# A change to a kernel

A Trainium2 kernel in Tile for eight cores. Each change is traced through the code before it is run; then its result is given, and at the end why.

## The inputs

From the reference program:

~~~python
kernel_name = 'mk_adaln_d1_jaxref_r8_c0fe92'
~~~

The reference program's inputs, by name, type and shape, before any split over the cores:

~~~text
L0_attn_hidden_states: bfloat16 [1, 2048, 512]
L0_attn_W_in: bfloat16 [2048, 512]
L0_attn_conv_w: bfloat16 [1024, 4]
L0_attn_conv_b: bfloat16 [1024]
L0_attn_Wx: bfloat16 [64, 1024]
L0_attn_dt_ln_w: bfloat16 [32]
L0_attn_b_ln_w: bfloat16 [16]
L0_attn_c_ln_w: bfloat16 [16]
L0_attn_Wdt: bfloat16 [1024, 32]
L0_attn_dt_bias: bfloat16 [1024]
L0_attn_A: bfloat16 [1024, 16]
L0_attn_D_param: bfloat16 [1024]
L0_attn_W_out: bfloat16 [512, 1024]
L0_ffn_W: bfloat16 [512, 512]
L0_ffn_b: bfloat16 [512]
L0_ffn_A: bfloat16 [512, 32]
L0_ffn_Bmat: bfloat16 [32, 512]
L0_ffn_LiMEs: bfloat16 [8, 32]
L0_c: bfloat16 [1, 512]
L0_wmod: bfloat16 [512, 3072]
~~~

## The kernel

This version passes the check below. Parts that the changes do not touch are left out, as marked.

~~~python
from concourse import mybir
import concourse.bass as bass
from concourse.libnrt import CoreAddress
from concourse.replica_groups import get_dma_mask_from_physical, logical_to_physical_core_id
AF = mybir.ActivationFunctionType
OP = mybir.AluOpType
AX = mybir.AxisListType
ET = mybir.EngineType
BF = mybir.dt.bfloat16
F32 = mybir.dt.float32
# ... lines 11 to 17 stand in the diff
        "L0_attn_conv_w": (SHARD, None),
        "L0_attn_conv_b": (SHARD,),
        "L0_attn_Wx": (None, SHARD),
        "L0_attn_Wdt": (SHARD, None),
# ... lines 22 to 24 left out
        "L0_attn_W_out": (SHARD, None),
        "L0_ffn_W": (SHARD, None),
        "L0_ffn_b": (SHARD,),
        "L0_ffn_Bmat": (None, SHARD),
    }
def kernel(tc, ins, outs):
    nc = tc.nc
    G = [list(range(8))]
    x = ins["L0_attn_hidden_states"]
    out = outs[0]
    pid = nc.partition_id()
    from contextlib import ExitStack
    with ExitStack() as es:
        cp = es.enter_context(tc.sbuf_pool(name="const", bufs=1))
        wk = es.enter_context(tc.sbuf_pool(name="work", bufs=2))
        big = es.enter_context(tc.sbuf_pool(name="big", bufs=1))
        rg = es.enter_context(tc.sbuf_pool(name="ring", bufs=3))
        ps = es.enter_context(tc.psum_pool(name="ps", bufs=3))
        psw = es.enter_context(tc.psum_pool(name="psw", bufs=2))
        psx = es.enter_context(tc.psum_pool(name="psx", bufs=1))
        psy = es.enter_context(tc.psum_pool(name="psy", bufs=1))
        es.enter_context(tc.manual_schedule(engines={ET.PE, ET.Activation, ET.DVE, ET.Pool, ET.SP}))
        def row(ap1d):
            return ap1d.unsqueeze(0)
        def col(ap1d):
            return ap1d.unsqueeze(1)
        cpx = es.enter_context(tc.sbuf_pool(name="xch", bufs=1))
        moda = cpx.tile([128, 8, 2], F32, name="moda")
        hfall = big.tile([128, N * 514], BF, name="hfall", tag="hs")
        hf = []
        hf2 = big.tile([128, 4096], BF, name="hf2")
        for c, (base, T) in enumerate(CHUNKS):
            v = hf2[:] if c == 2 else hfall[:, base * 4:(base + T) * 4]
            hf.append(v.rearrange("p (r k a t) -> p r k a t", r=8, k=4, a=2))
        rps = [cpx.tile([64, 8, T // 8], BF, name=f"rp{c}") for c, (b_, T) in enumerate(CHUNKS)]
        bcd = [nc.dram_tensor(f"bcd{c}", [64, 2, 8, T // 16], BF) for c, (b_, T) in enumerate(CHUNKS)]
        dts = [cpx.tile([32, 2, 8, T // 16], BF, name=f"dt{c}") for c, (b_, T) in enumerate(CHUNKS)]
        plA = cpx.tile([128, 8, 512], BF, name="plA")
        plB = cpx.tile([128, 8, 424], BF, name="plB")
        yrs = [cpx.tile([128, 8, 128], BF, name=f"yr{g}") for g in range(2)]
# ... lines 65 to 68 left out
        dsts += [[plA[:]], [yrs[0][:]], [yrs[1][:]], [mr[:]], [plB[:]]]
        XMOD, XH, XA, XN, XW, XY, XM = 0, (1, 2, 3), (4, 6, 8), (5, 7, 9), (10, 14), (11, 12), 13
        cm = tc.collective(replica_groups=G, shared_outs=[d for l in dsts for d in l], sems=len(dsts))
        cc = cm.__enter__()
        def xsend(i, *sends):
            inc = 0
            for dst, src, kw in sends:
# ... lines 76 to 82 stand in the diff
            nc.sync.dma_start(out=xt[g][off:off + To, :], in_=x[0, bass.ds(pid * To + base, To), :])
        cT = cp.tile([128, 4], BF, name="cT")
        nc.scalar.dma_start(out=cT[:], in_=ins["L0_c"][0, :].rearrange("(k p) -> p k", p=128))
        wm = ins["L0_wmod"].rearrange("(k p) m -> p k m", p=128)
        wmc = cp.tile([128, 2, 4, 128], BF, name="wmc")
        for j in range(2):
            nc.scalar.dma_start(out=wmc[:, j, :, :], in_=wm[:, :, bass.ds(pid * 128 + 1536 * j, 128)])
        W_in = ins["L0_attn_W_in"]
        wnat = cp.tile([128, 2, H], BF, name="wnat")
        for j in range(2):
            nc.sync.dma_start(out=wnat[:, j, :], in_=W_in[bass.ds(pid * DC + D * j, DC), :])
# ... lines 94 to 99 left out
        small = cp.tile([128, 4 + 1 + 1 + N], BF, name="small")
        nc.sync.dma_start(out=small[:, 0:4], in_=ins["L0_attn_conv_w"][:, :])
        nc.sync.dma_start(out=small[:, 4:5], in_=col(ins["L0_attn_conv_b"][:]))
        wx = cp.tile([64, DC], BF, name="wx")
        nc.sync.dma_start(out=wx[:], in_=ins["L0_attn_Wx"][:, :])
        nc.sync.dma_start(out=small[:, 5:6], in_=col(ins["L0_attn_D_param"][:]))
        nc.sync.dma_start(out=small[:, 6:6 + N], in_=ins["L0_attn_A"][:, :])
        wdt = cp.tile([128, R], BF, name="wdt")
        nc.sync.dma_start(out=wdt[:], in_=ins["L0_attn_Wdt"][:, :])
        dtb = cp.tile([1, DC], BF, name="dtb")
        nc.sync.dma_start(out=dtb[:], in_=row(ins["L0_attn_dt_bias"][:]))
        lnw = cp.tile([64, 1], BF, name="lnw")
# ... lines 112 to 118 stand in the diff
        nc.gpsimd.memset(blk[0:32, 0:32], 1.0 / 32)
        nc.gpsimd.memset(blk[0:32, 32:64], 0.0)
        nc.gpsimd.memset(blk[32:64, 0:32], 0.0)
        nc.gpsimd.affine_select(out=blk[32:64, 32:48], in_=blk[32:64, 32:48], compare_op=OP.is_ge, fill=0.0,
# ... lines 123 to 125 left out
        def ln_stats(src):
            st = wk.tile([128, 6], F32, name="bnst")
            nc.vector.bn_stats(st[:], src[:])
# ... lines 129 to 131 left out
            nc.vector.tensor_scalar(rs[:], mv[:, 1:2], 1e-5, None, OP.add)
            nc.gpsimd.tensor_tensor(rs[:], rs[:], mhalf[:, 0:1], OP.pow)
            return mv, rs
        def ln_apply(src, mv, rs, nb=1):
            xn = wk.tile([128, H], BF, name="xn")
            w = H // nb
            for b in range(nb):
                nc.vector.tensor_scalar(xn[:, b * w:(b + 1) * w], src[:, b * w:(b + 1) * w], mv[:, 0:1], rs[:],
                                        OP.subtract, OP.mult)
            return xn
        def transpose4(xn):
            p = ps.tile([128, 4, 128], BF, tag="m", name="ptr")
            for k in range(4):
                nc.tensor.transpose(p[:, k, :], xn[:, k * 128:(k + 1) * 128], ident[:])
            return p
# ... lines 147 to 152 stand in the diff
        nc.vector.memset(eps6[:], 1e-6)
        eps5 = cp.tile([128, 1], F32, name="eps5")
# ... lines 155 to 161 stand in the diff
            off = own[c][1]
            ho = wk.tile([128, 4, 2, To // 2], BF, name=f"ho{c}", bufs=1)
            nc.vector.tensor_copy(ho[:], p[:, :, off:off + To].rearrange("p k (t a) -> p k a t", a=2))
            return ho
        def hf_view(c, k):
            return hf[c][:, :, k, :, :].rearrange("p r a t -> p a r t")
        def h_send(c, ho):
            xsend(XH[c], (hf[c], ho[:], dict(repeat="R p k a t -> S p R k a t")))
        def warm(n):
            pwm = psw.tile([128, 512], F32, name="w")
            for i in range(n):
                nc.tensor.matmul(pwm[:], ident[:], ones[:], start=True, stop=True)
        warm(7)
# ... lines 175 to 178 left out
        pmod = ps.tile([128, 2], F32, tag="m", name="pmod")
# ... lines 180 to 184 left out
        xsend(XMOD, (moda[:], mown[:], dict(repeat="R p e -> S p R e")))
        warm(2)
        xn0 = ln_apply(xt[0], *st0)
        p0 = transpose4(xn0)
        ho0 = hf_out(0, p0)
        h_send(0, ho0)
# ... lines 191 to 205 stand in the diff
        for k in range(4):
            nc.vector.tensor_scalar(wT[:, 0, k, :], wTr[:, 0, k, :], ca1[:, k:k + 1], None, OP.mult)
        sab = cp.tile([128, 2, 4], BF, name="sab")
        nc.vector.tensor_copy(sab[:, 0, :], moda[:, 0:4, 0])
        nc.vector.tensor_tensor(sab[:, 1, :], moda[:, 0:4, 0], sab[:, 0, :], OP.subtract)
        bu = cp.tile([128, 2], F32, name="bu")
        def w_bias(j):
            pbu = ps.tile([128, 1], F32, tag="m", name="pbu")
            for i in range(8):
                nc.tensor.matmul(pbu[:], wTr[:, j, i % 4, :], sab[:, i // 4, i % 4:i % 4 + 1],
                                 start=(i == 0), stop=(i == 7))
            nc.vector.tensor_copy(bu[:, j:j + 1], pbu[:])
        p1 = transpose4(xn1)
        pwx = ps.tile([128, 64], BF, tag="m", name="ptr")
# ... lines 220 to 227 stand in the diff
        dconv = cp.tile([128, 4, 128], BF, name="dconv")
        for k in range(4):
            nc.gpsimd.tensor_scalar(dconv[:, k, :], identf[:], smf[:, k:k + 1], None, OP.mult)
        h_send(2, ho2)
        Af = smf[:, 6:6 + N]
# ... lines 233 to 302 stand in the diff
                          dict(rearrange="R p a S t -> S p R a t")))
        praws, sqs, pmss, rss, nrms = {}, {}, {}, {}, {}
        def ssm_sum(c):
            To = CHUNKS[c][1] // 8
            praws[c] = ps.tile([64, To], F32, tag="m", name="praw")
            for r in range(8):
                nc.tensor.matmul(praws[c][:], ident[0:64, 0:64], rps[c][:, r, :], start=(r == 0), stop=(r == 7))
        def ssm_raw(c):
            To = CHUNKS[c][1] // 8
            raw = wk.tile([64, To], F32, name=f"raw{c}", bufs=1)
            nc.vector.tensor_copy(raw[:], praws[c][:])
            praws[c] = raw
        def ssm_sq(c):
            sqs[c] = wk.tile([64, CHUNKS[c][1] // 8], BF, name=f"sq{c}", bufs=1)
            nc.scalar.activation(sqs[c][:], praws[c][:], AF.Square)
        def ssm_ms(c):
            To = CHUNKS[c][1] // 8
            pmss[c] = ps.tile([64, To], F32, tag="m", name="pms")
            nc.tensor.matmul(pmss[c][:], blk[:], sqs[c][:], start=True, stop=True)
        def ssm_rs(c):
            rss[c] = wk.tile([64, CHUNKS[c][1] // 8], F32, name=f"rs{c}", bufs=1)
            nc.scalar.activation(rss[c][:], pmss[c][:], AF.Ln, bias=eps6[:])
            nc.scalar.activation(rss[c][:], rss[c][:], AF.Exp, scale=-0.5)
        def ssm_nrm(c):
            nrms[c] = wk.tile([64, CHUNKS[c][1] // 8], BF, name=f"nrm{c}", bufs=1)
            nc.vector.scalar_tensor_tensor(out=nrms[c][:], in0=praws[c][:], scalar=lnwf[:], in1=rss[c][:],
                                           op0=OP.mult, op1=OP.mult)
        def ag_send(c):
            nv = nrms[c][:].rearrange("p (a t) -> p a t", a=2)
            kw = dict(repeat="R p a t -> S p a R t")
            xsend(XN[c], (bcd[c][:, :, :, :], nv, kw), (dts[c][:], nv[0:32], kw))
        deltas, dus, dss = {}, {}, {}
        def alloc_delta(c):
            T = CHUNKS[c][1]
            deltas[c] = big.tile([128, T], F32, name="delta", bufs=2)
            dus[c] = big.tile([128, T], BF, name="du", bufs=2)
# ... lines 339 to 363 stand in the diff
            nc.gpsimd.tensor_tensor(dss[c][:], deltas[c][:, 0:T // 2], deltas[c][:, T // 2:T], OP.add)
        steps = []
        for c, (base, T) in enumerate(CHUNKS):
            w = 1024 // T
# ... lines 368 to 374 stand in the diff
            c, n, w = steps[s]
            T = CHUNKS[c][1]
            t = rg.tile([128, w, T], BF, name=nm, bufs=bufs)
            nc.sync.dma_start(out=t[:], in_=bass.AP(bcd[c], (r0 + n) * T, [[0, 128], [T, w], [1, T]]))
            return t
        def A_b(s):
            bt_[s] = load_row(s, 32, "Bt", 4)
        def A_c(s):
            ct_[s] = load_row(s, 48, "Ct", 6)
        def A_bc(c):
            T = CHUNKS[c][1]
            bt = wk.tile([16, T // 2], BF, name="bt16", bufs=1)
            ct = wk.tile([16, T // 2], BF, name="ct16", bufs=1)
            nc.sync.dma_start(out=bt[:], in_=bass.AP(bcd[c], 32 * T, [[T, 16], [1, T // 2]]))
            nc.sync.dma_start(out=ct[:], in_=bass.AP(bcd[c], 48 * T, [[T, 16], [1, T // 2]]))
            btct[c] = (bt, ct)
        def B_exp(s):
            c, n, w = steps[s]
            T = CHUNKS[c][1]
            aeos[s] = rg.tile([128, w, T], BF, name="aeo", bufs=5)
            Ps[s] = rg.tile([128, w, T // 2], F32, name="P", bufs=4)
            for i in range(w):
                nc.scalar.activation(aeos[s][:, i, :], deltas[c][:], AF.Exp, scale=Af[:, n + i:n + i + 1])
            for i in range(w):
                nc.scalar.activation(Ps[s][:, i, :], dss[c][:], AF.Exp, scale=Af[:, n + i:n + i + 1])
        def C_b(s):
            c, n, w = steps[s]
            T = CHUNKS[c][1]
            bs[s] = rg.tile([128, w, T], BF, name="b", bufs=3)
            nc.vector.tensor_tensor(bs[s][:], dus[c][:].unsqueeze(1).to_broadcast([128, w, T]), bt_[s][:],
                                    OP.mult)
        def C_w(s):
            c, n, w = steps[s]
            T = CHUNKS[c][1]
            Tp = T // 2
            w2 = rg.tile([128, w, Tp], BF, name="w2", bufs=2)
            nc.vector.tensor_tensor(w2[:], aeos[s][:, :, Tp:T], bs[s][:, :, 0:Tp], OP.mult)
            ws[s] = psw.tile([128, w, Tp], F32, name="w")
            nc.tensor.matmul(ws[s][:], ident[:], bs[s][:, :, Tp:T], start=True, stop=False)
            nc.tensor.matmul(ws[s][:], ident[:], w2[:], start=False, stop=True)
        Sc = {}
        def D_scan(s):
            c, n, w = steps[s]
            Tp = CHUNKS[c][1] // 2
# ... lines 419 to 426 left out
            S = Sc[c]
# ... lines 428 to 430 left out
        def E_q(s):
            c, n, w = steps[s]
            Tp = CHUNKS[c][1] // 2
            qs[s] = rg.tile([128, w, Tp], BF, name="q", bufs=4)
            nc.vector.tensor_tensor(qs[s][:], aeos[s][:, :, 0:Tp], Sc[c][:, n:n + w, 0:Tp], OP.mult)
        def F_sc(s, eng):
            c, n, w = steps[s]
            T = CHUNKS[c][1]
            Tp = T // 2
            scs[s] = rg.tile([128, w, Tp], BF, name="sc", bufs=4)
            eng.tensor_tensor(scs[s][:], Sc[c][:, n:n + w, 1:Tp + 1], ct_[s][:, :, Tp:T], OP.mult)
        def F_qc(s, eng):
            c, n, w = steps[s]
            Tp = CHUNKS[c][1] // 2
            qcs[s] = rg.tile([128, w, Tp], BF, name="qc", bufs=4)
            eng.tensor_tensor(qcs[s][:], qs[s][:], ct_[s][:, :, 0:Tp], OP.mult)
        ys = {}
        dcbs = {}
        def cb_pre(c):
            Tp = CHUNKS[c][1] // 2
# ... lines 451 to 456 left out
        def cb_post(c):
            Tp = CHUNKS[c][1] // 2
            dcb = wk.tile([128, Tp], BF, name="dcb", bufs=1)
            nc.vector.tensor_tensor(dcb[:], dcbs[c][:], dus[c][:, 0:Tp], OP.mult)
            dcbs[c] = dcb
        def y_init(c):
            Tp = CHUNKS[c][1] // 2
            ys[c] = [psy.tile([128, Tp], F32, name=f"y{a}") for a in range(2)]
            for a in range(2):
                nc.tensor.matmul(ys[c][a][:], dD[:], us[c][:, a, :], start=True, stop=False)
            nc.tensor.matmul(ys[c][0][:], ident[:], dcbs[c][:], start=False, stop=False)
        def G_y(s):
            c, n, w = steps[s]
            for a, t in ((1, scs[s]), (0, qcs[s])):
                for i in range(w):
                    nc.tensor.matmul(ys[c][a][:], ident[:], t[:, i, :], start=False, stop=(n + i == N - 1))
        y2 = [big.tile([128, 1024], BF, name=f"y2_{g}", tag=f"y2_{g}") for g in range(2)]
        def y_out(c):
            base, T = CHUNKS[c]
            Tp = T // 2
            g, o = (0, base) if c < 2 else (1, 0)
            for a in ((0, 1) if c < 2 else (1, 0)):
                nc.vector.tensor_tensor(y2[g][:, o:o + T].rearrange("p (t a) -> p a t", a=2)[:, a, :], ys[c][a][:],
                                        gs_[c][:, a * Tp:(a + 1) * Tp], OP.mult)
        tw = {}
        pl = cp.tile([128, 936], BF, name="pl")
        nc.gpsimd.memset(pl[:, 800:936], 0.0)
        wk_bm = cp.tile([R, 64], F32, name="bmh")
# ... lines 485 to 491 stand in the diff
            tw["srep"] = srep
        def w_gate2():
            p = psw.tile([128, 2, 64], F32, tag="w", name="pg")
            for k in range(8):
                nc.tensor.matmul(p[:], tw["srep"][:, k, :], wmr[:, k % 4, :, :], start=(k == 0), stop=(k == 7))
            tw["pg"] = p
        def w_gate3():
            p = tw["pg"]
            pgs = wk.tile([128, 2, 64], F32, name="pgs", bufs=1)
            nc.vector.tensor_copy(pgs[:], p[:])
            sg = wk.tile([128, 2, 64], F32, name="gsg", bufs=1)
            nc.vector.tensor_scalar(sg[:], pgs[:], 0.0, 2.0, OP.is_ge, OP.mult)
            mag = wk.tile([128, 2, 64], F32, name="gmag", bufs=1)
            nc.vector.scalar_tensor_tensor(out=mag[:], in0=pgs[:], scalar=-1.0, in1=pgs[:], op0=OP.mult, op1=OP.max)
            nc.vector.tensor_scalar(mag[:], mag[:], 0.25, None, OP.max)
            go = wk.tile([128, 2, 64], F32, name="go", bufs=1)
            nc.vector.scalar_tensor_tensor(out=go[:], in0=sg[:], scalar=-1.0, in1=mag[:], op0=OP.add, op1=OP.mult)
            tw["go"] = go
# ... lines 510 to 516 stand in the diff
        def w_evict1():
            nc.vector.tensor_tensor(pl[:, 0:512].rearrange("p (k o) -> p k o", k=8), tw["p1"][:],
                                    tw["go"][:, 0:1, :].to_broadcast([128, 8, 64]), OP.mult)
        def w_trans2():
            p = psw.tile([128, 5, 64], BF, tag="w", name="ptr")
            for k in range(4):
                nc.tensor.transpose(p[:, k, :], wf_n[:, k * 128:(k + 1) * 128], ident[0:64, 0:64])
            nc.tensor.transpose(p[0:R, 4, 0:8], li[:], ident[0:8, 0:8])
            tw["p2"] = p
        def w_evict2():
            go, p = tw["go"], tw["p2"]
            nc.vector.tensor_tensor(pl[:, 512:768].rearrange("p (k o) -> p k o", k=4), p[:, 0:4, :],
                                    go[:, 1:2, :].to_broadcast([128, 4, 64]), OP.mult)
# ... lines 530 to 535 stand in the diff
            nc.gpsimd.tensor_copy(pl[0:1, 928:936], bro[:, 0:8])
        def w_send(i):
            if i == 0:
                xsend(XW[0], (plA[:], pl[:, 0:512], dict(repeat="R p f -> S p R f")))
            else:
                xsend(XW[1], (plB[:], pl[:, 512:936], dict(repeat="R p f -> S p R f")))
# ... lines 542 to 545 left out
        bms = plB[0:R, :, 352:416]
        brow8 = plB[0:1, 0, 416:424]
        x1s = [cp.tile([128, H], F32, name=f"x1_{g}") for g in range(2)]
        zts = [cp.tile([R, 128], BF, name=f"zt_{g}") for g in range(2)]
        mx = cp.tile([128, 2], F32, name="mx")
# ... lines 551 to 560 stand in the diff
                nc.tensor.matmul(tt[g]["X"][:], ident[:], xt[g][:], start=True, stop=False)
            for r in range(lo, hi):
                nc.tensor.matmul(tt[g]["X"][:], yrs[g][:, r, :], woT[:, r, :, :], start=False, stop=(r == 7))
        def t_ln1(g):
            X = tt[g]["X"]
            st = wk.tile([128, 6], F32, name="bnst")
            nc.vector.bn_stats(st[:], X[:])
            mv = wk.tile([128, 2], F32, name="bnmv")
            nc.vector.bn_aggr(mv[:], st[:])
# ... lines 570 to 576 stand in the diff
            pt = []
            for h in range(2):
                p = ps.tile([128, 2, 128], BF, tag="m", name="ptr")
# ... lines 580 to 582 left out
            tt[g]["pt"] = pt
        def t_mod(g):
            pt = tt[g]["pt"]
            hT = [wk.tile([128, 128], BF, name=f"hT{g}_{k}", bufs=1) for k in range(4)]
            for k in range(4):
                if g == 0 or k < 2:
                    nc.scalar.activation(hT[k][:], pt[k], AF.Identity, scale=tw["cb"][:, k:k + 1],
                                         bias=moda[:, k, 1:2])
                else:
# ... lines 592 to 597 stand in the diff
            for k in range(4):
                nc.tensor.matmul(pz[:], fa[:, k, :], hT[k][:], start=(k == 0), stop=(k == 3))
            pa = ps.tile([64, 16], F32, tag="m", name="pa")
# ... lines 601 to 603 left out
            nc.tensor.matmul(pa[:, 0:8], ones[0:1, 0:64], brow8, start=False, stop=True)
            tt[g]["pa"] = pa
            nc.scalar.copy(zts[g][:], pz[:])
        def t_anchor(g):
            pa = tt[g]["pa"]
            nc.tensor.matmul(pa[:, 8:16], zts[g][:].rearrange("p (t a) -> p a t", a=2)[:, 1, :], tw["liT"][:],
                             start=True, stop=True)
            nc.vector.tensor_reduce(mx[64 * g:64 * g + 64, :], pa[:].rearrange("p (s e) -> p s e", s=2), axis=AX.X,
                                    op=OP.max, apply_absolute_value=True)
            nc.vector.tensor_copy(hsl[64 * g:64 * g + 64, :], pa[:])
        def t_h(g, lo=0, hi=5):
            hT = tt[g]["hT"]
            if lo == 0:
                tt[g]["F"] = (psx if g == 0 else psw).tile([128, 512], F32, name=("x" if g == 0 else "w"))
            for k in range(lo, min(hi, 4)):
                nc.tensor.matmul(tt[g]["F"][:], hT[k][:], wfT[:, k, :, :], start=(k == 0), stop=False)
# ... lines 620 to 686 stand in the diff
        def at(s, f, *a):
            bg[s].append(lambda: f(*a))
# ... lines 689 to 736 stand in the diff
            at(s0 + 1, cb_post, c)
# ... lines 738 to 781 stand in the diff
        t_send(1)
        warm(4)
        t_oproj(1, 0, 8)
        t_ln1(1)
        t_ln2(1)
        t_mod(1)
        t_z(1)
        t_anchor(1)
        xsend(XM, (mr[:], mx[:], dict(repeat="R p e -> S p R e")))
        cm.__exit__(None, None, None)
        of = big.tile([128, 2, 8, H], BF, name="of", tag="hs")
# ... lines 793 to 796 left out
        t_h(1, 0, 2)
        gm = wk.tile([128, 2], F32, name="gm")
        nc.vector.tensor_reduce(gm[:], mr[:].rearrange("p r e -> p e r"), axis=AX.X, op=OP.max)
        pm = ps.tile([2, 128], F32, tag="m", name="pm")
        nc.tensor.transpose(pm[:], gm[:], identf[:])
        t_h(1, 2, 4)
        m1 = wk.tile([2, 1], F32, name="m1")
        nc.vector.tensor_reduce(m1[:], pm[:], axis=AX.X, op=OP.max)
        md = wk.tile([2, 2], F32, name="md")
        nc.vector.tensor_scalar(md[:], identf[0:2, 0:2], m1[:], None, OP.mult)
        pb = ps.tile([128, 2], F32, tag="m", name="pb")
        nc.tensor.matmul(pb[:], onesf[:], md[:], start=True, stop=True)
        t_h(1, 4, 5)
# ... lines 810 to 854 left out
        def store(g, ranks, src):
            for c, (base, T) in enumerate(CHUNKS):
# ... lines 857 to 860 left out
                dst = out[0, base:base + T, :].rearrange("(r t) h -> t r h", r=8)
                eng = nc.sync if off == 0 else nc.scalar
                eng.dma_start(out=dst[:, ranks[0]:ranks[1], :], in_=src[off:off + To])
        for arm in tc.SwitchCoreId([ET.Pool, ET.SP, ET.Activation]):
            rank = arm.logical % 8
            phys = [logical_to_physical_core_id(arm.logical - rank + r, arm.node_id_4) for r in range(8)]
            if rank:
                to = CoreAddress.from_physical(phys[0])
                for g in range(2):
                    cc2.remote_dma(of[:, g, rank, :], ob[g][:], remote_sem=cc2.sems[2 * g + rank // 4], pid=to.pnc,
# ... lines 871 to 880 left out
~~~

## The check

Each version is built for the chip and then run in the instruction-level simulator with its race detector on. The run must end, and the outputs must be finite and agree with the reference within bounds. A version can fail by a data race, a semaphore race, a deadlock, NaN or inf, wrong values, a read of memory that it has not written, or a refusal by the build. The simulator fills memory that was never written with NaN and refuses most reads of bytes that still belong to an earlier tile. Tile gives a tile its slot at its first write; tiles of one tag take their slots in the order in which the code first writes them, while other ready work may be reordered; a deadlock over slots is found when the kernel is built.

## Change 1, to the kernel above

~~~diff
--- before.py
+++ after.py
@@ -11,7 +11,8 @@
 H, D, N, R, L = 512, 1024, 16, 32, 2048
 NCORE = 8
 DC = D // NCORE
-CHUNKS = [(0, 512), (512, 512), (1024, 1024)]
+CHUNKS = [(0, 256), (256, 768), (1024, 1024)]
+BLK = [256, 384, 512]
 SHARD = ("core_a", "core_b", "hbm")
 def input_shard_spec():
     return {
@@ -76,7 +77,7 @@
                 inc += cc.remote_dma_broadcast_einops(dst, src, remote_sem=cc.sems[i], **kw)
             cc.wait_inc(cc.sems[i], inc, acquire=dsts[i])
         xt = [cp.tile([128, H], BF, name=f"xt{g}") for g in range(2)]
-        own = [(0, 0), (0, 64), (1, 0)]
+        own = [(0, 0), (0, 32), (1, 0)]
         for c, (base, T) in enumerate(CHUNKS):
             To = T // NCORE
             g, off = own[c]
@@ -112,7 +113,7 @@
         nc.gpsimd.dma_start(out=lnw[0:32, :], in_=col(ins["L0_attn_dt_ln_w"][:]))
         nc.gpsimd.dma_start(out=lnw[32:48, :], in_=col(ins["L0_attn_b_ln_w"][:]))
         nc.gpsimd.dma_start(out=lnw[48:64, :], in_=col(ins["L0_attn_c_ln_w"][:]))
-        mhalf = cp.tile([128, 128], F32, name="mhalf")
+        mhalf = cp.tile([128, 1], F32, name="mhalf")
         nc.gpsimd.memset(mhalf[:], -0.5)
         blk = cp.tile([64, 64], BF, name="blk")
         nc.gpsimd.memset(blk[:], 1.0 / 16)
@@ -147,6 +148,22 @@
         nc.scalar.preload_act_table_set("silu_and_others")
         ce = cp.tile([128, 4], F32, name="ce")
         nc.scalar.activation(ce[:], cT[:], AF.Silu)
+        wo_n = cp.tile([64, D], BF, name="wo_n")
+        wf_n = cp.tile([64, H], BF, name="wf_n")
+        wmr = cp.tile([128, 4, 2, 64], BF, name="wmr")
+        fa = cp.tile([128, 4, R], BF, name="fa")
+        bro = cp.tile([1, 64], BF, name="bro")
+        bmo = cp.tile([R, 64], BF, name="bmo")
+        li = cp.tile([8, R], BF, name="li")
+        nc.scalar.dma_start(out=wmr[:, :, 0, :], in_=wm[:, :, bass.ds(pid * 64 + 2 * H, 64)])
+        nc.scalar.dma_start(out=wmr[:, :, 1, :], in_=wm[:, :, bass.ds(pid * 64 + 5 * H, 64)])
+        nc.scalar.dma_start(out=wo_n[:], in_=ins["L0_attn_W_out"][:, :])
+        nc.scalar.dma_start(out=wf_n[:], in_=ins["L0_ffn_W"][:, :])
+        nc.scalar.dma_start(out=li[:], in_=ins["L0_ffn_LiMEs"][:, :])
+        def tail_loads():
+            nc.sync.dma_start(out=fa[:], in_=ins["L0_ffn_A"].rearrange("(k p) d -> p k d", p=128))
+            nc.sync.dma_start(out=bro[:], in_=row(ins["L0_ffn_b"][:]))
+            nc.sync.dma_start(out=bmo[:], in_=ins["L0_ffn_Bmat"][:, :])
         ones = cp.tile([128, 512], BF, name="ones")
         nc.vector.memset(ones[:], 1.0)
         eps6 = cp.tile([64, 1], F32, name="eps6")
@@ -155,7 +172,7 @@
         nc.vector.memset(eps5[:], 1e-5)
         upre = big.tile([128, 2, 2 + L // 2], BF, name="upre")
         nc.vector.memset(upre[:, :, 0:2], 0.0)
-        S_tiles = [hfall[:, 4096:4096 + N * 258].rearrange("p (n t) -> p n t", n=N), big.tile([128, N, 258], BF, name="S1", tag="Sb")]
+        S_tiles = [hfall[:, 4096:4096 + N * 130].rearrange("p (n t) -> p n t", n=N), big.tile([128, N, 386], BF, name="S1", tag="Sb")]
         nc.vector.memset(S_tiles[0][:, :, 0:1], 0.0)
         def hf_out(c, p):
             To = CHUNKS[c][1] // NCORE
@@ -191,15 +208,17 @@
         ho1 = hf_out(1, p0)
         h_send(1, ho1)
         wTr = cp.tile([128, 2, 4, 128], BF, name="wTr")
-        def w_in(j):
+        def w_in(j, copy):
             p = ps.tile([128, 4, 128], BF, tag="m", name="ptr")
             for k in range(4):
                 nc.tensor.transpose(p[:, k, :], wnat[:, j, k * 128:(k + 1) * 128], ident[:])
-            nc.scalar.copy(wTr[:, j, :, :], p[:])
-        w_in(0)
+            copy(wTr[:, j, :, :], p[:])
+        w_in(0, nc.scalar.copy)
         xn1 = ln_apply(xt[1], *st1)
         smf = cp.tile([128, 6 + N], F32, name="smf")
         nc.vector.tensor_copy(smf[:], small[:, 0:6 + N])
+        ncb = cp.tile([128, 1], F32, name="ncb")
+        nc.vector.tensor_scalar(ncb[:], small[:, 4:5], -1.0, None, OP.mult)
         ca1 = cp.tile([128, 4], F32, name="ca1")
         nc.vector.tensor_scalar(ca1[:], moda[:, 4:8, 0], 1.0, None, OP.add)
         wT = cp.tile([128, 2, 4, 128], BF, name="wT")
@@ -220,8 +239,6 @@
         nc.tensor.transpose(pwx[:], wx[:], ident[0:64, 0:64])
         wxT = cp.tile([128, 64], BF, name="wxT")
         nc.scalar.copy(wxT[:], pwx[:])
-        warm(3)
-        w_bias(0)
         ho2 = hf_out(2, p1)
         lnwf = cp.tile([64, 1], F32, name="lnwf")
         nc.vector.tensor_copy(lnwf[:], lnw[:])
@@ -233,70 +250,65 @@
         dD = cp.tile([128, 128], BF, name="dD")
         nc.gpsimd.tensor_scalar(dD[:], identf[:], smf[:, 5:6], None, OP.mult)
         wdtT = cp.tile([R, DC], BF, name="wdtT")
-        wo_n = cp.tile([64, D], BF, name="wo_n")
-        wf_n = cp.tile([64, H], BF, name="wf_n")
-        wmr = cp.tile([128, 4, 2, 64], BF, name="wmr")
-        fa = cp.tile([128, 4, R], BF, name="fa")
-        bro = cp.tile([1, 64], BF, name="bro")
-        bmo = cp.tile([R, 64], BF, name="bmo")
-        li = cp.tile([8, R], BF, name="li")
-        def tail_loads():
-            nc.gpsimd.memset(wmr[:, 0, 0, 0:1], 0.0)
-            nc.sync.dma_start(out=wmr[:, :, 0, :], in_=wm[:, :, bass.ds(pid * 64 + 2 * H, 64)])
-            nc.sync.dma_start(out=wmr[:, :, 1, :], in_=wm[:, :, bass.ds(pid * 64 + 5 * H, 64)])
-            nc.sync.dma_start(out=wo_n[:], in_=ins["L0_attn_W_out"][:, :])
-            nc.sync.dma_start(out=wf_n[:], in_=ins["L0_ffn_W"][:, :])
-            nc.sync.dma_start(out=fa[:], in_=ins["L0_ffn_A"].rearrange("(k p) d -> p k d", p=128))
-            nc.sync.dma_start(out=bro[:], in_=row(ins["L0_ffn_b"][:]))
-            nc.sync.dma_start(out=bmo[:], in_=ins["L0_ffn_Bmat"][:, :])
-            nc.sync.dma_start(out=li[:], in_=ins["L0_ffn_LiMEs"][:, :])
         us = [big.tile([128, 2, T // 2], BF, name=f"u{c}") for c, (b_, T) in enumerate(CHUNKS)]
         gs_ = [big.tile([128, T], BF, name=f"g{c}") for c, (b_, T) in enumerate(CHUNKS)]
         pps = [big.tile([64, T], BF, name=f"pp{c}", tag=("pp" if c < 1 else f"pp{c}")) for c, (b_, T) in enumerate(CHUNKS)]
         def inproj(c, j, b, pool=None):
-            p = psx.tile([128, 512], F32, name="x") if pool is psx else ps.tile([128, 512], F32, tag="m", name="pu")
+            B = BLK[c]
+            p = psx.tile([128, B], F32, name="x") if pool is psx else ps.tile([128, B], F32, tag="m", name="pu")
             for k in range(4):
                 v = hf_view(c, k)
-                if CHUNKS[c][1] > 512:
+                if c:
                     v = v[:, b, :, :]
                 nc.tensor.matmul(p[:], wT[:, j, k, :], v, start=(k == 0), stop=(k == 3))
             return p
         def u_evict(c, b, p, eng="act"):
             base, T = CHUNKS[c]
             Tp, pb = T // 2, base // 2
-            if T == 512:
-                nc.scalar.activation(upre[:, :, 2 + pb:2 + pb + Tp], p[:].rearrange("p (a t) -> p a t", a=2),
-                                     AF.Identity, bias=bu[:, 0:1])
+            if c == 0:
+                dst, src = upre[:, :, 2:2 + Tp], p[:].rearrange("p (a t) -> p a t", a=2)
             else:
-                if eng == "act":
-                    nc.scalar.activation(upre[:, b, 2 + pb:2 + pb + Tp], p[:], AF.Identity, bias=bu[:, 0:1])
-                else:
-                    nc.vector.tensor_scalar(upre[:, b, 2 + pb:2 + pb + Tp], p[:], bu[:, 0:1], None, OP.add)
-        def conv(c, a):
+                dst, src = upre[:, b, 2 + pb:2 + pb + Tp], p[:]
+            if eng == "act":
+                nc.scalar.activation(dst, src, AF.Identity, bias=bu[:, 0:1])
+            else:
+                nc.vector.tensor_scalar(dst, src, bu[:, 0:1], None, OP.add)
+        def conv(c, a, pool=None):
             base, T = CHUNKS[c]
             Tp = T // 2
             q = 2 + base // 2
             E, O = upre[:, 0, :], upre[:, 1, :]
             taps = [[(0, O, -2), (1, E, -1), (2, O, -1), (3, E, 0)],
                     [(0, E, -1), (1, O, -1), (2, E, 0), (3, O, 0)]]
-            p = ps.tile([128, Tp], F32, tag="m", name="pc")
+            p = psx.tile([128, Tp], F32, name="x") if pool is psx else ps.tile([128, Tp], F32, tag="m", name="pc")
             for i, (k, s, d) in enumerate(taps[a]):
                 nc.tensor.matmul(p[:], dconv[:, k, :], s[:, q + d:q + d + Tp], start=(i == 0), stop=(i == 3))
             return p
         def u_silu(c, a, p):
             nc.scalar.activation(us[c][:, a, :], p[:], AF.Silu, bias=smf[:, 4:5])
+        ues = {}
+        def u_exp(c, a, p):
+            ues[a] = wk.tile([128, CHUNKS[c][1] // 2], F32, name="ue", tag="t2k", bufs=3)
+            nc.scalar.activation(ues[a][:], p[:], AF.Exp, scale=-1.0, bias=ncb[:])
+        def u_fin(c, a, p):
+            e = ues[a]
+            nc.vector.tensor_scalar(e[:], e[:], 1e30, 1.0, OP.min, OP.add)
+            nc.vector.reciprocal(e[:], e[:])
+            nc.vector.scalar_tensor_tensor(out=us[c][:, a, :], in0=p[:], scalar=smf[:, 4:5], in1=e[:],
+                                           op0=OP.add, op1=OP.mult)
         def g_silu(c, b, p):
-            nc.scalar.activation(gs_[c][:, b * 512:(b + 1) * 512], p[:], AF.Silu, bias=bu[:, 1:2])
+            B = BLK[c]
+            nc.scalar.activation(gs_[c][:, b * B:(b + 1) * B], p[:], AF.Silu, bias=bu[:, 1:2])
         def ssm_partial(c, eng):
-            T = CHUNKS[c][1]
+            T, B = CHUNKS[c][1], BLK[c]
             uf = us[c][:].rearrange("p a t -> p (a t)")
-            for b in range(T // 512):
-                p = ps.tile([64, 512], F32, tag="m", name="pss")
-                nc.tensor.matmul(p[:], wxT[:], uf[:, b * 512:(b + 1) * 512], start=True, stop=True)
+            for b in range(T // B):
+                p = ps.tile([64, B], F32, tag="m", name="pss")
+                nc.tensor.matmul(p[:], wxT[:], uf[:, b * B:(b + 1) * B], start=True, stop=True)
                 if eng == "act":
-                    nc.scalar.copy(pps[c][:, b * 512:(b + 1) * 512], p[:])
+                    nc.scalar.copy(pps[c][:, b * B:(b + 1) * B], p[:])
                 else:
-                    nc.vector.tensor_copy(pps[c][:, b * 512:(b + 1) * 512], p[:])
+                    nc.vector.tensor_copy(pps[c][:, b * B:(b + 1) * B], p[:])
         def a2a_send(c):
             xsend(XA[c], (rps[c][:].rearrange("p r (a t) -> p r a t", a=2),
                           pps[c][:].rearrange("p (a s t) -> p a s t", a=2, s=8),
@@ -339,25 +351,26 @@
             dss[c] = big.tile([128, T // 2], F32, name="dsum", bufs=2)
         zp_ = {}
         def dt_proj(c, b):
+            B = BLK[c]
             dtf = dts[c][:].rearrange("p a r t -> p (a r t)")
-            p = ps.tile([128, 512], F32, tag="m", name="pz")
-            nc.tensor.matmul(p[:], dtb[:], ones[0:1, :], start=True, stop=False)
-            nc.tensor.matmul(p[:], wdtT[:], dtf[:, b * 512:(b + 1) * 512], start=False, stop=True)
+            p = ps.tile([128, B], F32, tag="m", name="pz")
+            nc.tensor.matmul(p[:], dtb[:], ones[0:1, 0:B], start=True, stop=False)
+            nc.tensor.matmul(p[:], wdtT[:], dtf[:, b * B:(b + 1) * B], start=False, stop=True)
             zp_[c, b] = [p, None]
         def softplus(c, b):
             p = zp_[c, b][0]
-            t = wk.tile([128, 512], F32, name="spt", tag="t2k", bufs=2)
+            t = wk.tile([128, BLK[c]], F32, name="spt", tag="t2k", bufs=3)
             nc.scalar.activation(t[:], p[:], AF.Abs)
             nc.scalar.activation(t[:], t[:], AF.Exp, scale=-1.0)
             nc.scalar.activation(t[:], t[:], AF.Ln, bias=1.0)
             zp_[c, b][1] = t
         def mk_delta(c, b):
             p, t = zp_[c, b]
-            sl = slice(b * 512, (b + 1) * 512)
+            sl = slice(b * BLK[c], (b + 1) * BLK[c])
             nc.vector.scalar_tensor_tensor(out=deltas[c][:, sl], in0=p[:], scalar=0.0, in1=t[:],
                                            op0=OP.max, op1=OP.add)
         def mk_du(c, b, eng):
-            sl = slice(b * 512, (b + 1) * 512)
+            sl = slice(b * BLK[c], (b + 1) * BLK[c])
             eng.tensor_tensor(dus[c][:, sl], deltas[c][:, sl], us[c][:].rearrange("p a t -> p (a t)")[:, sl], OP.mult)
         def mk_ds(c):
             T = CHUNKS[c][1]
@@ -368,7 +381,7 @@
             for n in range(0, N, w):
                 steps.append((c, n, w))
         NS = len(steps)
-        first = [0, 8, 16]
+        first = [0, 4, 20]
         bt_, ct_, aeos, Ps, bs, ws, qs, qcs, scs = {}, {}, {}, {}, {}, {}, {}, {}, {}
         btct = {}
         def load_row(s, r0, nm, bufs):
@@ -485,7 +498,7 @@
         def w_gate1():
             slo = cp.tile([128, 4], F32, name="slo")
             nc.vector.tensor_tensor(slo[:], ce[:], scv[:], OP.subtract)
-            srep = wk.tile([128, 8, 128], BF, name="srep", tag="t2k", bufs=2)
+            srep = wk.tile([128, 8, 128], BF, name="srep", tag="t2k", bufs=3)
             for k in range(4):
                 nc.vector.tensor_scalar(srep[:, k, :], ones[:, 0:128], ce[:, k:k + 1], None, OP.mult)
                 nc.vector.tensor_scalar(srep[:, 4 + k, :], ones[:, 0:128], slo[:, k:k + 1], None, OP.mult)
@@ -510,7 +523,7 @@
             tw["cb"] = cp.tile([128, 4], F32, name="cb1")
             nc.vector.tensor_scalar(tw["cb"][:], moda[:, 4:8, 1], 1.0, None, OP.add)
         def w_trans1():
-            p = psx.tile([128, 8, 64], BF, tag="x", name="ptr")
+            p = psw.tile([128, 8, 64], BF, tag="w", name="ptr")
             for k in range(8):
                 nc.tensor.transpose(p[:, k, :], wo_n[:, k * 128:(k + 1) * 128], ident[0:64, 0:64])
             tw["p1"] = p
@@ -530,6 +543,8 @@
             nc.vector.tensor_copy(pl[:, 768:800].rearrange("p (k o) -> p k o", k=4), p[:, 0:4, 0:8])
             tw["liT"] = cp.tile([R, 8], BF, name="liT")
             nc.vector.tensor_copy(tw["liT"][:], p[0:R, 4, 0:8])
+        def w_evict3():
+            go = tw["go"]
             nc.gpsimd.tensor_tensor(pl[0:1, 800:864], bro[:], go[0:1, 1, :], OP.mult)
             nc.gpsimd.tensor_scalar(wk_bm[:], bmo[:], 0.5, None, OP.mult)
             nc.gpsimd.tensor_tensor(pl[0:R, 864:928], wk_bm[:], go[0:R, 1, :], OP.mult)
@@ -551,10 +566,12 @@
         hsl = cp.tile([128, 16], F32, name="hsl")
         tt = [{}, {}]
         def t_send(g):
-            nblk = 2 if g == 0 else 1
-            xsend(XY[g], (yrs[g][:].rearrange("p r (b t) -> p r b t", b=nblk),
-                          y2[g][:].rearrange("p (b s t) -> p b s t", b=nblk, s=8),
-                          dict(rearrange="R p b S t -> S p R b t")))
+            kw = dict(rearrange="R p S t -> S p R t")
+            if g == 0:
+                xsend(XY[0], (yrs[0][:, :, 0:32], y2[0][:, 0:256].rearrange("p (s t) -> p s t", s=8), kw),
+                      (yrs[0][:, :, 32:128], y2[0][:, 256:1024].rearrange("p (s t) -> p s t", s=8), kw))
+            else:
+                xsend(XY[1], (yrs[1][:], y2[1][:].rearrange("p (s t) -> p s t", s=8), kw))
         def t_oproj(g, lo, hi):
             if lo == 0:
                 tt[g]["X"] = (psx if g == 0 else psw).tile([128, 512], F32, name=("x" if g == 0 else "w"))
@@ -570,7 +587,6 @@
             rs = wk.tile([128, 1], F32, name="bnrs")
             nc.scalar.activation(rs[:], mv[:, 1:2], AF.Ln, bias=eps5[:])
             nc.scalar.activation(rs[:], rs[:], AF.Exp, scale=-0.5)
-            nc.scalar.copy(x1s[g][:], X[:])
             tt[g]["st"] = (mv, rs)
         def t_ln2(g):
             xn = ln_apply(tt[g]["X"], *tt[g]["st"], nb=2)
@@ -592,6 +608,7 @@
                     nc.vector.tensor_scalar(hT[k][:], pt[k], tw["cb"][:, k:k + 1], moda[:, k, 1:2],
                                             OP.mult, OP.add)
             tt[g]["hT"] = hT
+            nc.scalar.copy(x1s[g][:], tt[g]["X"][:])
         def t_z(g):
             hT = tt[g]["hT"]
             pz = ps.tile([R, 128], F32, tag="m", name="pzt")
@@ -620,67 +637,64 @@
             if hi == 5:
                 nc.tensor.matmul(tt[g]["F"][:], ones[0:1, 0:128], brow, start=False, stop=False)
         p = inproj(0, 0, 0)
+        w_bias(0)
         u_evict(0, 0, p)
-        tail_loads()
-        w_in(1)
-        warm(2)
+        w_in(1, nc.vector.tensor_copy)
+        for k in range(4):
+            nc.vector.tensor_scalar(wT[:, 1, k, :], wTr[:, 1, k, :], ca1[:, k:k + 1], None, OP.mult)
         pc = [conv(0, a) for a in range(2)]
         for a in range(2):
             u_silu(0, a, pc[a])
-        p = inproj(1, 0, 0)
-        u_evict(1, 0, p)
-        w_gate1()
+        w_bias(1)
+        p = inproj(0, 1, 0, psx)
+        g_silu(0, 0, p)
+        nc.scalar.preload_act_table_set("natural_log_exp_and_others")
         ssm_partial(0, "dve")
         a2a_send(0)
-        for k in range(4):
-            nc.vector.tensor_scalar(wT[:, 1, k, :], wTr[:, 1, k, :], ca1[:, k:k + 1], None, OP.mult)
-        w_bias(1)
-        pc = [conv(1, a) for a in range(2)]
-        for a in range(2):
-            u_silu(1, a, pc[a])
+        for b in range(2):
+            u_evict(1, b, inproj(1, 0, b), "dve")
+        w_gate1()
         ssm_sum(0)
         ssm_sq(0)
-        nc.scalar.preload_act_table_set("natural_log_exp_and_others")
         ssm_ms(0)
         ssm_rs(0)
         ssm_nrm(0)
         ag_send(0)
-        ssm_partial(1, "dve")
-        a2a_send(1)
-        for b in range(2):
-            u_evict(2, b, inproj(2, 0, b, (psx, None)[b]), "dve")
         pwd = ps.tile([R, DC], BF, tag="m", name="ptr")
         nc.tensor.transpose(pwd[:], wdt[:], ident[:])
         nc.scalar.copy(wdtT[:], pwd[:])
+        pc = [conv(1, a, (psx, None)[a]) for a in range(2)]
         w_gate2()
         w_gate3()
         w_trans1()
-        w_trans2()
-        w_evict1()
-        w_evict2()
         A_b(0)
         A_c(0)
         A_b(1)
         A_bc(0)
-        for s in range(1, 3):
+        for s in range(1, 4):
             A_c(s)
-            A_b(s + 1)
+            if s < 3:
+                A_b(s + 1)
+        tail_loads()
         alloc_delta(0)
         dt_proj(0, 0)
         softplus(0, 0)
-        ssm_sum(1)
-        ssm_sq(1)
-        ssm_ms(1)
+        for a in range(2):
+            u_exp(1, a, pc[a])
+        w_evict1()
+        w_trans2()
         mk_delta(0, 0)
         mk_ds(0)
         mk_du(0, 0, nc.vector)
         B_exp(0)
         C_b(0)
+        u_fin(1, 0, pc[0])
         C_w(0)
+        u_fin(1, 1, pc[1])
+        ssm_partial(1, "dve")
+        a2a_send(1)
         C_b(1)
-        ssm_rs(1)
-        ssm_nrm(1)
-        ag_send(1)
+        w_evict2()
         B_exp(1)
         B_exp(2)
         bg = {s: [] for s in range(NS + 3)}
@@ -689,48 +703,59 @@
         held = {}
         def hold(key, f, *a):
             held[key] = f(*a)
+        at(1, ssm_sum, 1)
+        at(1, ssm_sq, 1)
+        at(1, ssm_ms, 1)
+        at(1, ssm_rs, 1)
+        at(1, ssm_nrm, 1)
+        at(1, ag_send, 1)
+        for b in range(2):
+            at(b, lambda b=b: u_evict(2, b, inproj(2, 0, b), "dve"))
         at(2, alloc_delta, 1)
-        at(2, dt_proj, 1, 0)
-        at(2, softplus, 1, 0)
-        at(3, mk_delta, 1, 0)
+        for b in range(2):
+            at(2, dt_proj, 1, b)
+            at(2, softplus, 1, b)
+            at(3, mk_delta, 1, b)
         at(3, mk_ds, 1)
-        at(4, mk_du, 1, 0, nc.gpsimd)
+        for b in range(2):
+            at(3, mk_du, 1, b, nc.vector)
         for a in range(2):
-            at(2, lambda a=a: hold(("c", a), conv, 2, a))
-        at(2, lambda: hold("g1", inproj, 1, 1, 0, psx))
+            at(5, lambda a=a: hold(("c", a), conv, 2, a))
+        at(5, lambda: hold("g1", inproj, 1, 1, 0, psx))
         def visit():
             nc.scalar.preload_act_table_set("silu_and_others")
             u_silu(2, 0, held["c", 0])
-            p = inproj(0, 1, 0)
+            p = inproj(1, 1, 1)
             u_silu(2, 1, held["c", 1])
             g_silu(1, 0, held["g1"])
-            g_silu(0, 0, p)
+            g_silu(1, 1, p)
             nc.scalar.preload_act_table_set("natural_log_exp_and_others")
-        at(3, visit)
-        at(4, ssm_partial, 2, "dve")
-        at(5, a2a_send, 2)
-        at(6, ssm_sum, 2)
-        at(7, ssm_sq, 2)
-        at(7, ssm_ms, 2)
-        at(8, ssm_rs, 2)
-        at(9, ssm_nrm, 2)
-        at(9, ag_send, 2)
-        at(11, alloc_delta, 2)
+        at(6, visit)
+        at(7, ssm_partial, 2, "act")
+        at(7, a2a_send, 2)
+        at(9, ssm_sum, 2)
+        at(10, ssm_sq, 2)
+        at(10, ssm_ms, 2)
+        at(11, ssm_rs, 2)
+        at(12, ssm_nrm, 2)
+        at(12, ag_send, 2)
+        at(14, alloc_delta, 2)
         for b in range(2):
-            at(11, dt_proj, 2, b)
-            at(11 + b, softplus, 2, b)
-            at(12 + b, mk_delta, 2, b)
-        at(13, mk_ds, 2)
+            at(14, dt_proj, 2, b)
+            at(14 + b, softplus, 2, b)
+            at(15 + b, mk_delta, 2, b)
+        at(16, mk_ds, 2)
         for b in range(2):
-            at(13, mk_du, 2, b, (nc.vector, nc.gpsimd)[b])
-        at(6, w_send, 0)
-        at(12, w_send, 1)
+            at(17, mk_du, 2, b, nc.gpsimd)
+        at(4, w_evict3)
+        at(8, w_send, 0)
+        at(18, w_send, 1)
         def last_gates():
             nc.scalar.preload_act_table_set("silu_and_others")
             for b in range(2):
                 g_silu(2, b, inproj(2, 1, b))
             nc.scalar.preload_act_table_set("natural_log_exp_and_others")
-        at(29, last_gates)
+        at(33, last_gates)
         for c in range(3):
             s0 = first[c]
             at(s0, cb_pre, c)
@@ -738,44 +763,60 @@
             if c:
                 at(s0 + 2, y_out, c - 1)
             at(s0 + 2, y_init, c)
-        at(19, t_send, 0)
-        at(21, t_oproj, 0, 0, 4)
-        at(22, t_oproj, 0, 4, 8)
-        at(23, t_ln1, 0)
-        at(24, t_ln2, 0)
-        at(25, t_mod, 0)
-        at(26, t_z, 0)
-        at(27, t_anchor, 0)
-        at(27, t_h, 0)
+        at(23, t_send, 0)
+        at(25, t_oproj, 0, 0, 4)
+        at(26, t_oproj, 0, 4, 8)
+        at(27, t_ln1, 0)
+        at(28, t_ln2, 0)
+        at(29, t_mod, 0)
+        at(30, t_z, 0)
+        at(31, t_anchor, 0)
+        at(31, t_h, 0)
         for s in range(NS):
             if s + 4 < NS:
                 A_b(s + 4)
-            if s + 3 < NS:
+            if 4 <= s + 3 < NS:
                 A_c(s + 3)
             if s + 4 in first:
                 A_bc(steps[s + 4][0])
             D_scan(s)
             if s == NS - 1:
+                F_sc(s, nc.gpsimd)
+                E_q(s)
+                F_qc(s, nc.vector)
+                E_q(s - 1)
                 F_qc(s - 1, nc.vector)
-                F_sc(s, nc.vector)
+                G_y(s - 2)
+                break
             if s == 0:
                 C_w(1)
+            if s == 3:
+                E_q(s)
             for f in bg[s]:
                 f()
-            if s + 3 < NS:
-                B_exp(s + 3)
-            if s + 2 < NS:
-                C_b(s + 2)
-            E_q(s)
-            if s + 2 < NS:
-                C_w(s + 2)
-            if s < NS - 1:
-                F_sc(s, nc.gpsimd)
+            lead = {0: [3], 1: [], 2: [], 3: [4, 5, 6]}.get(s, [s + 3])
+            for i in lead:
+                if i < NS:
+                    B_exp(i)
+            ahead = {2: [], 3: [4, 5]}.get(s, [s + 2])
+            if s == 3:
+                for i in ahead:
+                    C_b(i)
+                    C_w(i)
+            else:
+                for i in ahead:
+                    if i < NS:
+                        C_b(i)
+                if s < NS - 2:
+                    E_q(s)
+                for i in ahead:
+                    if i < NS:
+                        C_w(i)
+            F_sc(s, nc.gpsimd)
             if s < NS - 2:
                 F_qc(s, nc.gpsimd)
             if s >= 2:
                 G_y(s - 2)
-        F_qc(NS - 1, nc.vector)
         G_y(NS - 2)
         G_y(NS - 1)
         y_out(2)
~~~

### Trace

1. The diff, in order.
- CHUNKS becomes 256/768/1024, and BLK gives block widths 256/384/512.
- `own` puts chunk 1 at row 32 of `xt[0]`.
- `mhalf` shrinks to one column.
- Tail weight tiles move up; five loads go to the ACT queue, and three stay in `tail_loads`.
- S tiles become 130 and 386 wide.
- `w_in` takes a copy function; `ncb` is new.
- `warm(3)` and an early `w_bias(0)` go.
- `inproj`, `g_silu`, `ssm_partial`, `dt_proj`, `softplus`, `mk_delta` and `mk_du` use BLK; `u_evict` and `conv` change too; `u_exp`/`u_fin` are new.
- Tag `t2k` gets 3 buffers, and `first` is [0, 4, 20].
- `w_trans1` moves to psw, and `w_evict3` splits off.
- `t_send(0)` becomes two sends, and the `x1s` copy moves to `t_mod`.
- The pre-loop order, the `at` table and the step loop are rewritten. In particular the chunk 1 exchange `ssm_sum`…`ag_send` moves from before the loop to `bg[1]`.

2. Shapes. `hf` of chunk 1 has 3072 columns = 8·4·2·48. `v[:, b]` is 8×48 = 384, which equals BLK[1]. Chunk 0 gives 2·8·16 = 256. `To` is 32, 96 and 128, and 32 + 96 = 128 rows fill `xt[0]`. `T // B` gives 1, 2, 2 blocks. `upre` for chunk 1 starts at 2 + 128, the column after chunk 0's end at 130. These close.

3. Steps. `w = 1024 // T` is 4, 1, 1, so there are 4 + 16 + 16 = 36 steps, and chunk 1 begins at step 4 and chunk 2 at step 20: `first` is right. `ws` is [128, 4, 128] F32 (2048 bytes), then 384 columns, then 512, each within one 2 KiB bank as the Trainium skill's PSUM page requires. `S_tiles[0]` ends at 4096 + 2080 = 6176 of 8224. The scan's own lines are left out.

4. Does the hand-made SiLU compute the same function? `ncb` is minus the conv bias, so `ue` = exp(-(p + b)). `u_fin` forms 1/(1 + ue) and multiplies it by `p + smf[:, 4:5]`. This is (p+b)·sigmoid(p+b). One input is PSUM and one SBUF, which is legal on VectorE. Both `pc` tiles live until `u_fin`: one in psx, one in "m".

5. Can tag `t2k` jam? First writes run `srep`, `spt`, `ue0`, `ue1`. The fourth waits for `srep`, last read by `w_gate2`, which is coded before `u_exp`. Then `spt` of chunk 1 comes at step 2, after `u_fin`. It closes.

6. Can psw jam? The order is `pg`, `p1`, `p2`, `ws[0]`, `ws[1]`. `p2` follows the read of `pg` in `w_gate3`; `ws[0]` follows `w_evict1`; `ws[1]` is coded in step 0 after `w_evict2`. No cycle. Tag "m" at step 1 may hold `praw`, `pms` and whatever `cb_pre` takes (those lines are left out). The next `inproj` stands after `ssm_nrm`, which lets `praw` go.

7. `t_send(0)`: `y2[0][:, 0:256]` is 8×32 into rows 0:32, and `256:1024` is 8×96 into 32:128, matching `own`. `inc` sums both sends, as `ag_send` does with its two. Closed.

8. Now the reads of chunk 1's exchanged rows. The writer of `bcd[1]` is `xsend(XN[c], (bcd[c][:, :, :, :], nv, kw), (dts[c][:], nv[0:32], kw))`, run by `at(1, ag_send, 1)`. So in code order it is traced inside step 1, at `for f in bg[s]: f()`.
The readers are `load_row`, with `in_=bass.AP(bcd[c], (r0 + n) * T, ...)`, and `A_bc`. Before the loop, `A_b` runs for 0, 1, 2, 3 and `A_c` for 0 to 3, all of chunk 0.
First trip, s = 0: `if s + 4 < NS: A_b(s + 4)` calls `A_b(4)`. `steps[4]` is (1, 0, 1), so it reads row 32 of `bcd[1]`. In the same trip `s + 4 in first` holds, 4 being in [0, 4, 20], so `A_bc(1)` reads rows 32 to 63 of `bcd[1]`.
Second trip, s = 1: `A_b(5)` and `A_c(4)` stand before `bg[1]` and read `bcd[1]` too. Only then is `ag_send(1)` traced, with its `cc.wait_inc(..., acquire=dsts[i])`.

9. Does anything else fill `bcd[1]` earlier or hold the loads back? `bcd` is a `nc.dram_tensor`, and `ag_send(1)` is the only printed call that targets chunk 1. Dependencies follow trace order, so a load traced before the send cannot depend on its acquire. The load of step 4 waits for a `Bt` slot of four, freed by `C_b(0)`. The `A_bc(1)` reads wait for the `bt16`/`ct16` slots that `cb_pre(0)` uses. None is a peer's arrival in `bcd[1]`. Was it different before? There `ag_send(1)` ran before the loop and the first read of `bcd[1]` was `A_b(8)` at s = 4. The new chunk boundary moved the reads to s = 0 while the send moved to step 1.

10. What does a machine do? A peer writes this core's `bcd[1]` once it has run its own `ssm_sum(1)`…`ag_send(1)`. That needs this core's `a2a_send(1)`, issued before the loop, and not the completion of the loads in steps 0 and 1. The peer therefore writes these DRAM bytes while nothing orders them with this core's DMA reads. A local write-after-read edge orders only this core's own send. The Trainium skill's DMA page gives a completion semaphore as the only ordering between DMAs, and no wait stands between these two. If the reads come first, they also fetch bytes never written, i.e. NaN, and `C_b(4)` multiplies them.

11. Chunk 2 for comparison: `ag_send(2)` is at step 12, and the first reads are `A_b(20)` and `A_bc(2)` at s = 16. In order. `dt_proj(1, b)` at step 2 comes after the acquire of `dts[1]` at step 1, also in order. Only the B and C rows of chunk 1 are early.

12. Remaining places. `w_send(0)` at step 8 follows `w_evict1`; `w_evict3` at 4 precedes `w_send(1)` at 18. `E_q(3)` is coded ahead of the step 3 work and the loop skips no `E_q`: NS-2 and NS-1 are done in the last trip. `fa`, `bro` and `bmo` load before their users. `qcs` and `scs` keep four slots against a lag of two.

13. Weighing. The early reads of `bcd[1]` are certain from the printed order. They can show as an unordered DRAM access against the peers' broadcast, as a read of unwritten DRAM, or as NaN further on. The conflict with the remote write is present on every schedule, and the race detector should meet it when the broadcast lands, ahead of any check of outputs. The forecast is a data race on `bcd[1]`, with an unwritten read as the near alternative.

Verdict before the run: it fails with a data race (chance of passing: 6 in 100).

### Result

The version produced NaN or inf.

~~~text
concourse.bass_interp.WorkerFailure: Worker process crashed during simulation: 1 (exit code 1), 2 (exit code 1), 3 (exit code 1), 4 (exit code 1), 5 (exit code 1), 6 (exit code 1), 7 (exit code 1), 8 (exit code 1)
Worker 1 raised bass_rust.NonfiniteError: bcd1 has 98304 nan elements, 100%
(The other workers' errors are in this exception's `raised`, and on stderr.)
~~~

## Trying a fix

Steps 8 to 10 found it. The message's `bcd1` is `bcd[1]`, and 98304 = 128 · 768 is one `load_row` read with w = 1, so `A_b(4)`, `A_b(5)` or `A_c(4)`. A repair must trace these and `A_bc(1)` after `ag_send(1)`; moving the loads keeps the exchange in step 1.

~~~diff
--- before.py
+++ after.py
@@ -774,9 +774,9 @@
         at(31, t_h, 0)
         for s in range(NS):
-            if s + 4 < NS:
+            if 2 <= s < NS - 4:
                 A_b(s + 4)
-            if 4 <= s + 3 < NS:
+            if 2 <= s < NS - 3:
                 A_c(s + 3)
-            if s + 4 in first:
+            if s + 4 in first[2:]:
                 A_bc(steps[s + 4][0])
             D_scan(s)
@@ -795,4 +795,9 @@
             for f in bg[s]:
                 f()
+            if s == 1:
+                A_b(4)
+                A_c(4)
+                A_b(5)
+                A_bc(1)
             lead = {0: [3], 1: [], 2: [], 3: [4, 5, 6]}.get(s, [s + 3])
             for i in lead:
~~~

All reads of `bcd[1]` now follow `ag_send(1)` and so wait for its count. Each row is still loaded once and in ring order, before `C_b(4)` in step 3, `F_sc(4)` and `cb_pre(1)` in step 4. The `Bt` and `Ct` slots taken have earlier last readers. The risk is a second fault later in the rewritten schedule, in left-out lines or a PSUM slot cycle; the recount of printed rings finds none. Chance of passing: 85 in 100.

The patched version passed the check.

The pass confirms that the reads of chunk 1 came too early. It tests both hunks together and neither alone, and the patched version was not run on a chip. The patch cures the fault and gives up the early prefetch in trip 0; `ag_send(1)` could instead move ahead of the loads, which no run tried. That `dsts[XN[1]]`, the `acquire=` of that send, holds `bcd[1]` rests on left-out lines. "The `Bt` and `Ct` slots taken have earlier last readers" fails for `A_c(4)`, which takes the fifth of six slots, never used before.

## Why change 1 failed

The deciding rule is settled from the tools' source: `wait_inc` by default executes nothing, and of this core's reads and writes of the acquired buffers it holds only the later ones. A load traced earlier waits for no arrival. The kernel before the change ran `ag_send(1)` before the loop.

On a chip the fault does harm: no semaphore orders the load behind the peers' writes, so stale DRAM can reach `C_b(4)` and `C_b(5)`.

The trace in hindsight. Steps 8 to 10 found the cause; step 13 chose the wrong symptom. It said "the race detector should meet it when the broadcast lands, ahead of any check of outputs". That left out a non-finite check on the read itself, though the check section says that memory never written is filled with NaN and that NaN or inf is a failure of its own. No semaphore orders the load and the peers' writes, but the message's 100% shows that in this run the read came before any of those writes reached the row that it read.

Step 10 stated this ("i.e. NaN") but carried the NaN on to `C_b(4)`; the message stops at `bcd1` itself. The access is unordered as step 10 says, but no run reported a race. Step 13 named an unwritten read as the near alternative, which was also not the reported class. The trace named no separate second fault, and the patched version showed none in the check.

To carry over. When a change moves the first step of a chunk, or the exchange that fills its rows, recompute the trip of every prefetch and check that it is traced after the exchange whose `acquire=` covers its source. If that source has no earlier writer and the load is free to issue first, the simulator can report NaN at the read before any race.
